# A change to a kernel

A Trainium2 kernel in raw Bass. Each change is traced through the code before it is run; then its result is given, and at the end why.

## The inputs

From the reference program:

~~~python
kernel_name = 'mk_lm_tower_d1_tok_ids1024_r4_835627'
~~~

The reference program's inputs, by name, type and shape:

~~~text
x: int32 [4, 512]
L0_tok_weight: float32 [256, 50257]
L0_tok_bias: float32 [256]
L0_attn_Wq: float32 [256, 128]
L0_attn_Wk: float32 [256, 128]
L0_attn_Wv: float32 [256, 256]
L0_attn_Wgk1: float32 [256, 16]
L0_attn_Wgk2: float32 [16, 128]
L0_attn_bgk2: float32 [128]
L0_attn_Wg: float32 [256, 256]
L0_attn_gnw: float32 [16]
L0_attn_Wo: float32 [256, 256]
L0_ffn_wq: float32 [256, 256]
L0_ffn_wk: float32 [256, 256]
L0_ffn_wv: float32 [256, 256]
L0_ffn_wo: float32 [256, 256]
L0_ffn_w_router: float32 [256, 8]
L0_ffn_wg: float32 [8, 256, 704]
L0_ffn_wu: float32 [8, 256, 704]
L0_ffn_wd: float32 [8, 704, 256]
L0_ffn_g1: float32 [256]
L0_ffn_g2: float32 [256]
~~~

## The kernel

This version passes the check below. Parts that the changes do not touch are left out, as marked.

~~~python
from contextlib import ExitStack
import numpy as np
import concourse.bass as bass
from concourse import mybir
ALU = mybir.AluOpType
ACT = mybir.ActivationFunctionType
AX = mybir.AxisListType
F32 = mybir.dt.float32
F16 = mybir.dt.float16
I32 = mybir.dt.int32
P = 128
B, T, D = 4, 512, 256
KC = D // P
TT = T // P
NT = B * TT
H = 16
DK, DV = 8, 16
HPG, G = 4, 4
LOW = 16
SUB = 64
HD = 16
VW = H * (HD + 1) + 32 - (HD + 1)
ST = 64
X, HID, TOP = 8, 704, 2
HC = [(c * P, min(P, HID - c * P)) for c in range(-(-HID // P))]
XT = (NT * P * TOP + X * (P - 1)) // P
ROWS = XT * P
# ... lines 28 to 30 left out
def shape_constants():
    i = np.arange(P)
    inv = 1.0 / 10000.0 ** (np.arange(0, HD, 2, dtype=np.float32) / HD)
    ang = np.einsum("i,j->ij", np.arange(T, dtype=np.float32), inv)
    cos = np.cos(np.concatenate([ang, ang], -1)).astype(np.float32)
    sin = np.sin(np.concatenate([ang, ang], -1)).astype(np.float32)
    sin[:, :HD // 2] *= -1
    tile = lambda a: np.ascontiguousarray(a.reshape(TT, P, HD).transpose(1, 0, 2).reshape(P, -1))
    gate = np.ones(T, np.float32)
    gate[::SUB] = 0
    rows = H * DK
    e_reset = np.ones((X, NT), np.float32)
    e_reset[:, 0] = 0
    f = lambda a: np.ascontiguousarray(a, np.float32)
    parts = [
        ("ident", f(np.eye(P))),
        ("upto", f(i[:, None] <= i[None, :])),
        ("before", f(i[:, None] < i[None, :])),
        ("ones", f(np.ones((P, P)))),
        ("cos", tile(cos)), ("sin", tile(sin)),
        ("powers", f(np.broadcast_to(np.float32(-0.5), (P, TT * H)))),
# ... lines 52 to 62 stand in the diff
        ("ident16", np.eye(P)),
        ("future_k", np.where(i[None, :] > i[:, None], NEVER, 0)),
        ("future_q", np.where(i[:, None] > i[None, :], NEVER, 0)),
    ]
    return packed(parts), packed(first), packed([(n, a.astype(np.float16)) for n, a in half])
def packed(parts):
# ... lines 69 to 72 left out
    return np.ascontiguousarray(np.concatenate([a for _, a in parts], 1)), where
UNROLL = True
CONST, CONST_FIRST, CONST_HALF = shape_constants()
class Arena:
    def __init__(self, tensor, words):
        self.tensor, self.words, self.at = tensor, words, 0
    def take(self, *shape, dtype=F32):
        n = int(np.prod(shape))
        words = n if dtype != F16 else n // 2
        assert self.at + words <= self.words, (self.at, words, self.words)
        ap = self.tensor[:, self.at:self.at + words]
        self.at += words
        if dtype != F32:
            ap = ap.bitcast(dtype)
        if len(shape) > 1:
            names = "abcd"[:len(shape)]
            ap = ap.rearrange(f"p ({' '.join(names)}) -> p {' '.join(names)}",
                              **{k: v for k, v in zip(names, shape)})
        return ap
def spread(ap, axis, n):
    ap = ap.unsqueeze(axis)
    shape = list(ap.shape)
    shape[axis] = n
    return ap.broadcast_to(shape)
def nds(t):
    return bass.ds(t, 1)
def repeat(eng, n, body):
    if UNROLL:
        for i in range(n):
            body(i)
    else:
        with eng.Fori(0, n) as i:
            body(i)
class Order:
    def __init__(self, eng, sem, base=0):
        self.eng, self.sem, self.base, self.n = eng, sem, base, 0
    def after(self, ins):
        self.n += 1
        ins.then_inc(self.sem, 1)
        self.eng.wait_ge(self.sem, self.base + self.n)
def linear_attention(nc, ctx, s):
    ar = Arena(s.scratch, s.scratch_words)
    xn = ar.take(TT, D)
    xT = ar.take(KC, T)
    z1T = ar.take(T)
    zb = ar.take(T)
    e1 = ar.take(T)
    ls = ar.take(T)
    e_in = ar.take(T)
    e_inv = ar.take(T)
    e_out = ar.take(T)
    qd = ar.take(TT, P)
    qi = ar.take(TT, P)
    qx = ar.take(HPG, TT, P)
    ka = ar.take(TT, P)
# ... lines 128 to 151 stand in the diff
    def _(eng):
        eng.wait_ge(s.ids_in, 16)
        for t in range(NT):
            nc.gpsimd.indirect_dma_start(
                out=s.h[:, t, :], out_offset=None, in_=s.table,
                in_offset=bass.IndirectOffsetOnAxis(ap=s.ids[:, t:t + 1], axis=0),
# ... lines 158 to 247 stand in the diff
                        m = eng.matmul(
                            ps[:, g, :].rearrange("p (j n) -> p j n", j=HPG)[:, :, i * SUB:(i + 1) * SUB],
                            k[32 * g:32 * g + 32, t, :], qx[32 * g:32 * g + 32, :, t, i * SUB:(i + 1) * SUB],
                            start=True, stop=True)
# ... lines 252 to 321 stand in the diff
            eng.tensor_tensor_scan(ls, c("subreset"), zb, 0.0, ALU.mult, ALU.add).then_inc(sem["ls"], 1)
            eng.wait_ge(sem["ls"], b + 1)
            ls_s = ls.rearrange("p (a n) -> p a n", n=SUB)
            eng.tensor_tensor(e_out.rearrange("p (a n) -> p a n", n=SUB),
# ... lines 326 to 332 stand in the diff
            kp = ps[:, 3, :].rearrange("p (t n) -> p t n", n=P)
            lo, hi = slice(0, SUB), slice(SUB, P)
# ... lines 335 to 385 stand in the diff
    n1 = ar.take(TT, D)
    n1T = ar.take(KC, T)
    qk = ar.take(2 * D)
    rot = ar.take(2 * D)
    sq = ar.take(TT, H, ST, dtype=F16)
    sk = ar.take(TT, H, ST, dtype=F16)
    qT = ar.take(H // 2, T, dtype=F16)
    kT = ar.take(H // 2, T, dtype=F16)
# ... lines 394 to 397 left out
    stats, mv, rn = ar.take(TT, 6), ar.take(TT, 2), ar.take(2, TT)
    ssq, r2 = ar.take(TT), ar.take(TT)
    oT = n1T
# ... lines 401 to 404 left out
    PER = 2 * X * KC // B
    heads = n1
    ps, c = s.psum, s.const
    at = {0: 0, 1: 4, 3: 7, 2: 8}
    block_of = lambda kt, qt: at[kt] + qt - kt
    names = ["mv", "rn", "n1", "n1Tp", "n1T", "qkp", "vp", "va", "rope", "hi", "stk", "sTp", "qT", "kT", "mp", "mx",
             "neg", "s2Tp", "q2T", "pp", "exp", "pv", "on", "oTp", "oT", "yp", "g", "ssq", "r2", "n2", "nTp",
             "nT", "lp", "lg", "qkr", "oq", "oqTp", "split", "w0", "w1", "dve", "act", "pool"]
    sem = {n: ctx.enter_context(nc.semaphore("att_" + n)) for n in names}
    block = ctx.enter_context(nc.Block())
    @block.gpsimd
    def _(eng):
        o = Order(eng, sem["pool"])
        def sequence(b):
            eng.wait_ge(sem["mv"], b + 1)
            eng.tensor_scalar(rn[:, 0, :], mv[:, :, 1], 1e-5, None, ALU.add).then_inc(sem["pool"], 1)
            eng.tensor_scalar(rn[:, 1, :], mv[:, :, 1], 1.0 + 1e-6, 1e-11, ALU.mult, ALU.add).then_inc(sem["pool"], 1)
            o.n += 2
            eng.wait_ge(sem["pool"], o.base + o.n)
            rf = rn.rearrange("p a t -> p (a t)")
            eng.tensor_tensor(rf, rf, c("powers")[:, 0:2 * TT], ALU.pow).then_inc(sem["rn"], 1)
            for n in range(PER):
                eng.wait_ge(sem[f"w{n % 2}"], 16 * (b * (PER // 2) + n // 2 + 1))
                w, w16, xk = stage[:, n % 2, :], (s.wg, s.wu)[n % 2], b * (PER // 2) + n // 2
                part = lambda i: w16[:, bass.ds(xk, 1), i, :].rearrange("p a n -> p (a n)")
                o.after(eng.tensor_scalar(w, w, W_SCALE, None, ALU.mult))
                o.after(eng.tensor_copy(part(0), w))
                eng.tensor_tensor(part(1), w, part(0), ALU.subtract).then_inc(sem["split"], 1)
            eng.wait_ge(sem["ssq"], (b + 1) * TT)
            o.after(eng.tensor_scalar(r2, ssq, 1.0 / D, 1e-6, ALU.mult, ALU.add))
            eng.tensor_tensor(r2, r2, c("powers")[:, 0:TT], ALU.pow).then_inc(sem["r2"], 1)
        repeat(eng, B, sequence)
    @block.sync
    def _(eng):
        def sequence(b):
            for n in range(PER):
                if b * PER + n >= 2:
                    eng.wait_ge(sem["split"], b * PER + n - 1)
                w, xk = s.wgu_dram[n % 2], b * (PER // 2) + n // 2
                eng.dma_start(stage[:, n % 2, :], w[bass.ds(xk, 1)].rearrange("a p n -> p (a n)"))\
                   .then_inc(sem[f"w{n % 2}"], 16)
        repeat(eng, B, sequence)
    @block.scalar
    def _(eng):
        o = Order(eng, sem["act"])
        def sequence(b):
            for k in range(KC):
                eng.wait_ge(sem["n1Tp"], b * KC + k + 1)
                eng.activation(n1T[:, k, :], ps[:, k, :], ACT.Copy).then_inc(sem["n1T"], 1)
            for t in range(TT):
                eng.wait_ge(sem["vp"], b * TT + t + 1)
                eng.activation(vh[:, t, :, 0:HD], ps[:, 4 + t % 2, 0:D].rearrange("p (h d) -> p h d", h=H),
                               ACT.Copy).then_inc(sem["va"], 1)
                eng.wait_ge(sem["rope"], b * TT + t + 1)
                hv = lambda a: a.rearrange("p (h d) -> p h d", h=H)
                two = lambda a: a.rearrange("p h (j d) -> p h j d", d=HD)
                eng.activation(two(sq[:, t, :, 0:2 * HD]), spread(hv(qk[:, 0:D]), 2, 2), ACT.Copy, scale=HD ** -0.5)\
                   .then_inc(sem["hi"], 1)
                eng.activation(two(sk[:, t, :, 0:3 * HD])[:, :, 0:3:2, :], spread(hv(qk[:, D:2 * D]), 2, 2), ACT.Copy)\
                   .then_inc(sem["hi"], 1)
# ... lines 465 to 473 left out
            for h in range(H):
# ... lines 475 to 477 left out
                src = ps[:, 3 * (h % 2):3 * (h % 2) + 3, :].rearrange("p a n -> p (a n)")[:, 0:10 * P]
                eng.activation(pT[:, h % 2, :], src, ACT.Exp).then_inc(sem["exp"], 1)
            for k in range(KC):
                eng.wait_ge(sem["oTp"], b * KC + k + 1)
                eng.activation(oT[:, k, :], ps[:, k, :], ACT.Copy).then_inc(sem["oT"], 1)
            for t in range(TT):
                eng.wait_ge(sem["g"], b * 2 + t // 2 + 1)
                eng.activation(rot[:, 0:D], x[:, t, :], ACT.Square, accum_out=ssq[:, t:t + 1]).then_inc(sem["ssq"], 1)
                eng.wait_ge(sem["ssq"], b * TT + t + 1)
            for k in range(KC):
                eng.wait_ge(sem["nTp"], b * KC + k + 1)
                eng.activation(nT[:, k, :], ps[:, 4 + k, :], ACT.Copy).then_inc(sem["nT"], 1)
        repeat(eng, B, sequence)
    @block.tensor
    def _(eng):
        eng.wait_ge(s.att_w_in, s.att_w_n)
        def sequence(b):
# ... lines 495 to 501 left out
            def project(t):
                if t >= 2:
                    eng.wait_ge(sem["qkr"], b * TT + t - 1)
                    eng.wait_ge(sem["va"], b * TT + t - 1)
                for k in range(KC):
                    m = eng.matmul(ps[:, 2 + t % 2, :], n1T[:, k, t * P:(t + 1) * P], s.wqkv[:, k, 0:2 * D],
                                   start=k == 0, stop=k == KC - 1)
                m.then_inc(sem["qkp"], 1)
                for k in range(KC):
                    m = eng.matmul(ps[:, 4 + t % 2, 0:D], n1T[:, k, t * P:(t + 1) * P], s.wqkv[:, k, 2 * D:3 * D],
                                   start=k == 0, stop=k == KC - 1)
                m.then_inc(sem["vp"], 1)
# ... lines 514 to 532 left out
            for t in range(TT):
                for a in range(H // 2):
# ... lines 535 to 537 left out
                    for r in range(2):
                        rows = slice(r * ST, (r + 1) * ST)
# ... lines 540 to 555 left out
            def scores(h):
                rows = slice((h % 2) * ST, (h % 2 + 1) * ST)
# ... lines 558 to 595 left out
            eng.wait_ge(sem["oT"], (b + 1) * KC)
            for t in range(TT):
# ... lines 598 to 600 left out
                if t % 2:
                    m.then_inc(sem["yp"], 1)
# ... lines 603 to 619 left out
    def _(eng):
        eng.wait_ge(s.att_w_in, s.att_w_n - 1)
        o = Order(eng, sem["dve"])
# ... lines 623 to 632 left out
        def sequence(b):
            row = lambda t: s.h[:, nds(b * TT + t), :].rearrange("p a d -> p (a d)")
            for t in range(TT):
                eng.bn_stats(stats[:, t, :], row(t)).then_inc(sem["dve"], 1)
            o.n += TT
            eng.wait_ge(sem["dve"], o.base + o.n)
# ... lines 639 to 643 left out
            m.then_inc(sem["mv"], 1)
            eng.wait_ge(sem["mv"], b + 1)
            eng.wait_ge(sem["dve"], o.base + o.n)
# ... lines 647 to 653 left out
            for t in range(TT):
                eng.wait_ge(sem["qkp"], b * TT + t + 1)
                if t:
                    eng.wait_ge(sem["hi"], b * TT * 2 + 2 * t)
                else:
                    eng.wait_ge(sem["hi"], b * TT * 2)
# ... lines 660 to 667 left out
                eng.tensor_tensor(qk, qk, rot, ALU.add).then_inc(sem["rope"], 1)
                eng.wait_ge(sem["rope"], b * TT + t + 1)
                o.after(eng.memset(sq[:, t, :, 3 * HD:3 * HD + 1], 0.0))
                eng.wait_ge(sem["hi"], (b * TT + t) * 2 + 2)
# ... lines 672 to 701 left out
            for i in range(2):
                eng.wait_ge(sem["yp"], b * 2 + i + 1)
                eng.tensor_tensor(x[:, 2 * i:2 * i + 2, :], x[:, 2 * i:2 * i + 2, :],
                                  ps[:, 2 + i, :].rearrange("p (t d) -> p t d", t=2), ALU.add).then_inc(sem["g"], 1)
            hb = s.h[:, bass.ds(b * TT, TT), :]
# ... lines 707 to 714 left out
            eng.tensor_copy(s.logits[:, bass.ds(b * TT, TT), :],
                            ps[:, 6, 0:TT * X].rearrange("p (t e) -> p t e", e=X)).then_inc(sem["lg"], 1)
        repeat(eng, B, sequence)
def routing(nc, ctx, s):
    ar = Arena(s.scratch, s.scratch_words)
    ar.at = s.wd_words
    stage = ar.take(DQ, DC, D)
    tx = lambda: ar.take(NT, X)
    eq, one1, one2, lg2, both, pref, tot = (tx() for _ in range(7))
# ... lines 724 to 727 left out
    cmp_t, own = ar.take(XT, X), ar.take(XT)
    tiles_i = ar.tensor[:, ar.at:ar.at + X].bitcast(I32)
    ps, c = s.psum, s.const
    names = ["both", "cnt", "slots", "e", "we", "dve", "pad", "wd0", "wd1", "wd2", "hi", "lo"]
    sem = {n: ctx.enter_context(nc.semaphore("route_" + n)) for n in names}
    block = ctx.enter_context(nc.Block())
    @block.vector
    def _(eng):
        o = Order(eng, sem["dve"])
# ... lines 737 to 747 left out
        eng.tensor_tensor(both, one1, one2, ALU.add).then_inc(sem["both"], 1)
        eng.tensor_tensor(w2s, m2, m1, ALU.subtract).then_inc(sem["e"], 1)
# ... lines 750 to 774 left out
        for n in range(X * DQ):
            eng.wait_ge(sem["hi"], n + 1)
            eng.scalar_tensor_tensor(s.wd[:, n * DC:(n + 1) * DC, 1, :], stage[:, n % DQ, :, :], W_SCALE,
                                     s.wd[:, n * DC:(n + 1) * DC, 0, :], ALU.mult, ALU.subtract).then_inc(sem["lo"], 1)
    @block.scalar
    def _(eng):
        eng.wait_ge(sem["e"], 1)
        eng.activation(w2s, w2s, ACT.Exp).then_inc(sem["we"], 1)
        for n in range(X * DQ):
            eng.wait_ge(sem[f"wd{n % DQ}"], 16 * DC * (n // DQ + 1))
            eng.activation(s.wd[:, n * DC:(n + 1) * DC, 0, :], stage[:, n % DQ, :, :], ACT.Copy, scale=W_SCALE)\
               .then_inc(sem["hi"], 1)
    @block.tensor
    def _(eng):
        eng.wait_ge(sem["both"], 1)
        rhs = both.rearrange("p t e -> p (t e)")
        eng.matmul(ps[:, 0, 0:NT * X], c("before"), rhs, start=True, stop=True)
        eng.matmul(ps[:, 1, 0:NT * X], c("ones"), rhs, start=True, stop=True).then_inc(sem["cnt"], 1)
    @block.sync
    def _(eng):
        eng.wait_ge(sem["pad"], 1)
        for n in range(X * DQ):
            x, q = divmod(n, DQ)
            if n >= DQ:
                eng.wait_ge(sem["lo"], n - DQ + 1)
# ... lines 800 to 803 left out
    def _(eng):
# ... lines 805 to 812 left out
def experts(nc, ctx, s):
    ar = Arena(s.scratch, s.scratch_words)
    ar.at = s.wd_words
# ... lines 816 to 818 left out
    xT = ar.take(2, 2, KC, P, dtype=F16)
# ... lines 820 to 822 left out
    ps, c = s.psum, s.const
    names = ["x0", "x1", "xTp", "xTh", "xT", "gp", "sil", "hid", "hTp", "hTh", "lo4", "hT", "yp", "y", "out0", "out1"]
    sem = {n: ctx.enter_context(nc.semaphore("exp_" + n)) for n in names}
    block = ctx.enter_context(nc.Block())
    rows = lambda dram, j: dram[bass.ds(j * P, P), :]
# ... lines 828 to 837 left out
    def _(eng):
        for r in range(2):
            eng.dma_start(xin[:, r, :], rows(s.rows, r)).then_inc(sem[f"x{r}"], 16)
        def tile(j, r, nth, first=False, last=False):
            if not (isinstance(j, int) and j + 2 >= XT):
                eng.wait_ge(sem["xTp"], j + 1)
                eng.dma_start(xin[:, r, :], rows(s.rows, j + 2)).then_inc(sem[f"x{r}"], 16)
            eng.wait_ge(sem["y"], j + 1)
            eng.dma_start(rows(s.results, j), y[:, r, :]).then_inc(sem[f"out{r}"], 16)
# ... lines 847 to 850 left out
    def _(eng):
        def load(r, nth):
# ... lines 853 to 855 left out
            m.then_inc(sem["xTp"], 1)
        def down(j, e, first=False):
# ... lines 858 to 867 left out
            m.then_inc(sem["yp"], 1)
        def expert(j):
            return eng.value_load(s.expert[0:1, bass.ds(j, 1)], min_val=0, max_val=X - 1)
        def tile(j, r, nth, first=False, last=False):
            e = expert(j)
            if first:
                load(0, 1)
            eng.wait_ge(sem["xT"], j + 1)
            for u in range(2):
                if not first:
                    eng.wait_ge(sem["hid"], 2 * j - 1 + u)
                for which, w in enumerate((s.wg, s.wu)):
                    n = 0
                    for k in range(KC):
                        for a, b in PRODUCTS:
                            n += 1
                            m = eng.matmul(ps[:, 2 * u + which, 0:HH], xT[:, r, a, k, :],
                                           w[:, bass.ds(e * KC + k, 1), b, u * HH:(u + 1) * HH]
                                           .rearrange("p a n -> p (a n)"), start=n == 1, stop=n == 3 * KC)
                m.then_inc(sem["gp"], 1)
            if not last:
                load(1 - r, nth)
            if not first:
                down(j - 1, expert(j - 1), first=isinstance(j, int) and j == 1)
            eng.wait_ge(sem["hid"], 2 * j + 2)
            for q, (h0, n) in enumerate(HC):
                m = eng.transpose(ps[0:n, 4 + q // 4, (q % 4) * P:(q % 4 + 1) * P], hid[:, r, h0:h0 + n], c("ident"))
            m.then_inc(sem["hTp"], 1)
            if last:
                down(j, e)
        turns(tile, eng)
    full = HID // P
# ... lines 900 to 902 left out
    def _(eng):
        def x_high(j, r):
            eng.wait_ge(sem["xTp"], j + 1)
            eng.activation(xT[:, r, 0, :, :], ps[:, 6, 0:D].rearrange("p (k n) -> p k n", k=KC), ACT.Copy)\
               .then_inc(sem["xTh"], 1)
        def tile(j, r, nth, first=False, last=False):
            if first:
                x_high(0, 0)
            for u in range(2):
                eng.wait_ge(sem["gp"], 2 * j + u + 1)
                eng.activation(hid[:, r, u * HH:(u + 1) * HH], ps[:, 2 * u, 0:HH], ACT.Silu, scale=1 / W_SCALE)\
                   .then_inc(sem["sil"], 1)
            if not last:
                x_high(j + 1, 1 - r)
            eng.wait_ge(sem["hTp"], j + 1)
            if not first:
                eng.wait_ge(sem["yp"], j)
            eng.activation(hT[:, 0, 0:full, :], chunk(full), ACT.Copy).then_inc(sem["hTh"], 1)
            eng.activation(hT[0:rest, 0, full, :], chunk(full + 1)[0:rest, full, :], ACT.Copy).then_inc(sem["hTh"], 1)
        turns(tile, eng)
    @block.vector
    def _(eng):
        def x_low(j, r):
            eng.wait_ge(sem["xTh"], j + 1)
            eng.tensor_tensor(xT[:, r, 1, :, :], ps[:, 6, 0:D].rearrange("p (k n) -> p k n", k=KC), xT[:, r, 0, :, :],
                              ALU.subtract).then_inc(sem["xT"], 1)
        def result(j, r, stored):
            eng.wait_ge(sem["yp"], j + 1)
# ... lines 931 to 933 left out
        def tile(j, r, nth, first=False, last=False):
            if first:
                x_low(0, 0)
            for u in range(2):
                eng.wait_ge(sem["sil"], 2 * j + u + 1)
                half = hid[:, r, u * HH:(u + 1) * HH]
                eng.scalar_tensor_tensor(half, ps[:, 2 * u + 1, 0:HH], 1 / W_SCALE, half, ALU.mult, ALU.mult)\
                   .then_inc(sem["hid"], 1)
            if not last:
                x_low(j + 1, 1 - r)
            if not first:
                result(j - 1, 1 - r, nth - 2)
            eng.wait_ge(sem["hTh"], 2 * j + 2)
            eng.tensor_tensor(hT[:, 1, 0:full, :], chunk(full), hT[:, 0, 0:full, :], ALU.subtract)\
               .then_inc(sem["lo4"], 1)
            eng.tensor_tensor(hT[0:rest, 1, full, :], chunk(full + 1)[0:rest, full, :], hT[0:rest, 0, full, :],
                              ALU.subtract).then_inc(sem["hT"], 1)
            if last:
                result(j, r, j // 2)
        turns(tile, eng)
def combine(nc, ctx, s, out):
    ar = Arena(s.scratch, s.scratch_words)
    got = ar.take(NT * TOP, D)
    names = ["y"]
    sem = {n: ctx.enter_context(nc.semaphore("comb_" + n)) for n in names}
# ... lines 959 to 963 left out
    def _(eng):
        for t in range(NT):
            for i in range(TOP):
                eng.indirect_dma_start(
                    out=got[:, t * TOP + i, :], out_offset=None, in_=s.results,
                    in_offset=bass.IndirectOffsetOnAxis(ap=s.slots[:, i, t:t + 1], axis=0)).then_inc(back[t], 16)
    @block.vector
    def _(eng):
# ... lines 972 to 979 left out
    def _(eng):
# ... lines 981 to 986 left out
def build(nc, a, out):
    s = Shared()
    with ExitStack() as ctx:
        sb = lambda name, shape, dt=F32: ctx.enter_context(nc.sbuf_tensor(name, shape, dt))
        sem = lambda name: ctx.enter_context(nc.semaphore(name))
        s.psum = ctx.enter_context(nc.psum_tensor("psum", [P, 8, 512], F32))
# ... lines 993 to 995 left out
        s.junk = sb("junk", [P, 4])
# ... lines 997 to 1000 left out
        const = sb("const", [P, CONST[0].shape[1]])
        const_half = sb("const_half", [P, CONST_HALF[0].shape[1]], F16)
# ... lines 1003 to 1005 left out
        s.ids = sb("ids", [P, NT], I32)
        s.table = a["table"]
        s.n2 = sb("n2", [P, NT, D])
        w3 = lambda name, n: sb(name, [P, KC, n])
        early = Arena(s.n2[:, :, :].rearrange("p t d -> p (t d)"), NT * D)
        s.gwq, s.gwk, s.wgk1, s.wvg, s.gwo = (early.take(KC, n) for n in (P, P, LOW, 2 * D, D))
        s.wgk2 = early.take(P)
        s.wg, s.wu = (sb(n, [P, X * KC, 2, HID], F16) for n in ("w_gate", "w_up"))
        s.wd_words = X * len(HC) * D
        s.wd = s.scratch[:, 0:s.wd_words].bitcast(F16).rearrange("p (q a n) -> p q a n", a=2, n=D)
        s.wgu_dram = [a[n].rearrange("x (k p) n -> (x k) p n", p=P) for n in ("wg", "wu")]
        s.wd_dram = a["wd"]
        sem_zero = sem("zero_set")
        s.rows = nc.dram_tensor("rows", [ROWS, D], F32).ap()
        s.results = nc.dram_tensor("results", [ROWS, D], F32).ap()
# ... lines 1021 to 1031 stand in the diff
        s.logits = sb("logits", [P, NT, X])
        s.wqkv, s.wo, s.wr = w3("wqkv", 3 * D), w3("wo", D), w3("wr", X)
        s.g1_t = sb("g1", [P, KC]); s.g1 = s.g1_t[:, :]
        s.g2_t = sb("g2", [P, D]); s.g2 = s.g2_t[:, :]
        s.ident16, s.future_k, s.future_q = (tables[n] for n in ("ident16", "future_k", "future_q"))
        s.att_w_in = sem("att_w_in")
        s.att_w_n = 16 * 7 + 1
        block = nc.Block()
        with block:
            @block.sync
            def _(eng):
                eng.dma_start(s.ids[:, :], a["ids"]).then_inc(s.ids_in, 16)
                for tile, name in ((const[:, :], "const"), (const_first, "const_first"), (const_half[:, :], "const_half")):
                    eng.dma_start(tile, a[name]).then_inc(s.const_in, 16)
                eng.dma_start(s.tok_bias, a["tok_bias"].partition_broadcast(P)).then_inc(s.vec_in, 16)
# ... lines 1047 to 1049 left out
                eng.dma_start(s.wgk1[:, :, :], kc("Wgk1")).then_inc(s.gla_w_in, 16)
                eng.dma_start(s.wgk2[0:LOW, :], a["Wgk2"]).then_inc(s.gla_w_in, 16)
                eng.dma_start(s.wvg[:, :, 0:D], kc("Wv")).then_inc(s.gla_w_in, 16)
                eng.dma_start(s.wvg[:, :, D:2 * D], kc("Wg")).then_inc(s.gla_w_in, 16)
                eng.dma_start(s.gwo[:, :, :], kc("Wo")).then_inc(s.gla_w_in, 16)
                for i, name in enumerate(("wq", "wk", "wv")):
                    eng.dma_start(s.wqkv[:, :, i * D:(i + 1) * D], kc(name)).then_inc(s.att_w_in, 16)
                eng.dma_start(s.wo[:, :, :], kc("wo")).then_inc(s.att_w_in, 16)
                eng.dma_start(s.wr[:, :, :], kc("w_router")).then_inc(s.att_w_in, 16)
# ... lines 1059 to 1065 stand in the diff
            def _(eng):
# ... lines 1067 to 1074 stand in the diff
            softmax_attention(nc, stage, s)
        with ExitStack() as stage:
            routing(nc, stage, s)
        with ExitStack() as stage:
            experts(nc, stage, s)
        with ExitStack() as stage:
            combine(nc, stage, s, out)
def kernel(**inputs):
    import concourse.bacc as bacc
    from concourse.bass_utils import run_bass_kernel_spmd as run
    src = {
        "ids": inputs["x"].reshape(NT, P).T,
        "table": inputs["L0_tok_weight"].T,
        "tok_bias": inputs["L0_tok_bias"],
        "const": CONST[0],
        "const_first": CONST_FIRST[0],
        "const_half": CONST_HALF[0],
    }
    for n in ("Wq", "Wk", "Wv", "Wgk1", "Wgk2", "bgk2", "Wg", "gnw", "Wo"):
        src[n] = inputs["L0_attn_" + n]
# ... lines 1095 to 1100 stand in the diff
    for name, v in src.items():
        v = np.ascontiguousarray(v)
        arrays["in_" + name] = v
        aps[name] = nc.dram_tensor("in_" + name, list(v.shape), mybir.dt.from_np(v.dtype), kind="ExternalInput").ap()
    out = nc.dram_tensor("out_y", [NT * P, D], F32, kind="ExternalOutput").ap()
    build(nc, aps, out)
    r = run(nc, [arrays], core_ids=[0])
    return r.results[0]["out_y"].reshape(B, T, D)
~~~

## The check

Each version is built for the chip and then run in the instruction-level simulator with its race detector on. The run must end, and the outputs must be finite and agree with the reference within bounds. A version can fail by a data race, a semaphore race, a deadlock, NaN or inf, wrong values, a read of memory that it has not written, or a refusal by the build. The simulator fills memory that was never written with NaN and refuses most reads of bytes that still belong to an earlier tile.

## Change 1, to the kernel above

~~~diff
--- before.py
+++ after.py
@@ -52,11 +52,14 @@
         ("rank8", f(np.broadcast_to(X - np.arange(X), (P, X)))),
         ("ereset", f(np.broadcast_to(e_reset.reshape(-1), (P, X * NT)))),
         ("xreset", f(np.broadcast_to(np.float32([0] + [1] * (X - 1)), (P, X)))),
+        ("eps", f(np.full((P, 1), 1e-5))),
         ("tileno", f(np.broadcast_to(np.arange(XT), (P, XT)))),
     ]
+    heads = i // DV
     first = [
         ("subreset", f(np.broadcast_to(gate, (P, T)))),
         ("headblock", f(np.arange(rows)[:, None] // DK == np.arange(H * DV)[None, :] // DV)),
+        ("headmean", f((heads[:, None] == heads[None, :]) / DV)),
         ("headmask", f((np.arange(rows)[:, None] // DK) % HPG == np.arange(HPG)[None, :])),
     ]
     half = [
@@ -128,24 +131,23 @@
     kb = ar.take(TT, P)
     ks = ar.take(TT, P)
     ksT = ar.take(TT, P)
-    vg = ar.take(TT, 2 * D)
+    vz = ar.take(TT, H // 2, 4, DV)
     att = ar.take(2, HPG, P)
-    state = ar.take(D)
+    state = ar.take(2, D)
     dstate = ar.take(D)
     dec = ar.take(TT)
-    th = ar.take(D)
-    sq = ar.take(D)
-    og = ar.take(TT, D)
-    ogT = xT
+    th = e_out
+    sg = ar.take(KC, T)
+    ogT = ar.take(KC, T)
     stats = ar.take(TT, 6)
     mv = ar.take(TT, 2)
     rstd = ar.take(TT)
-    ms = ar.take(H)
-    rms = ar.take(H)
     ps, c = s.psum, s.const
-    names = ["h", "mv", "rstd", "xn", "xTp", "xT", "z1p", "z1", "gkp", "qp", "kp", "vgp", "vg", "zb", "lsig",
-             "ls", "dout", "exps", "kst", "qx", "ksTp", "ksT", "ap", "att", "sp", "sadd", "op", "sq", "th", "ms",
-             "rms", "og", "ogTp", "ogT", "yp", "y", "dve", "act", "pool", "zeros"]
+    oT = lambda k: ps[:, 4 + k, :]
+    v_of = lambda t: vz[:, t, :, 0:4:3, :]
+    names = ["h", "mv", "rstd", "xn", "xTp", "xT", "z1p", "z1", "gkp", "qp", "kp", "vp", "v", "gp", "th", "sg", "zb",
+             "lsig", "ls", "dout", "exps", "kst", "qx", "ksTp", "ksT", "ap", "att", "used", "sp", "sadd", "oT", "sq",
+             "msp", "ln", "rinv", "og", "yp", "dve", "act", "pool"]
     sem = {n: ctx.enter_context(nc.semaphore("gla_" + n)) for n in names}
     block = ctx.enter_context(nc.Block())
     @block.gpsimd
@@ -158,90 +160,110 @@
             ).then_inc(s.rows_in[t // TT], 16)
         eng.wait_ge(s.const_in, 48)
         o = Order(eng, sem["pool"])
-        def sequence(b):
+        for b in range(B):
             eng.wait_ge(sem["mv"], b + 1)
+            if b:
+                eng.wait_ge(sem["xn"], b * TT)
             o.after(eng.tensor_scalar(rstd, mv[:, :, 1], 1e-5, None, ALU.add))
             eng.tensor_tensor(rstd, rstd, c("powers")[:, 0:TT], ALU.pow).then_inc(sem["rstd"], 1)
-            for t in range(TT):
-                eng.wait_ge(sem["ms"], b * TT + t + 1)
-                o.after(eng.tensor_scalar(rms, ms, 1.0 / DV, 1e-5, ALU.mult, ALU.add))
-                eng.tensor_tensor(rms, rms, c("powers")[:, 0:H], ALU.pow).then_inc(sem["rms"], 1)
-                eng.wait_ge(sem["rms"], b * TT + t + 1)
-        repeat(eng, B, sequence)
     @block.scalar
     def _(eng):
+        eng.wait_ge(s.const_in, 48)
         o = Order(eng, sem["act"])
-        def sequence(b):
+        def x_and_low_rank(b):
             for k in range(KC):
                 eng.wait_ge(sem["xTp"], b * KC + k + 1)
                 eng.activation(xT[:, k, :], ps[:, k, :], ACT.Copy).then_inc(sem["xT"], 1)
             eng.wait_ge(sem["z1p"], b + 1)
-            eng.activation(z1T[0:LOW, :], ps[0:LOW, 4, :], ACT.Copy).then_inc(sem["z1"], 1)
-            for t in range(TT):
-                eng.wait_ge(sem["vgp"], b * TT + t + 1)
-                eng.activation(vg[:, t, :], ps[:, 6 + t % 2, :], ACT.Copy).then_inc(sem["vg"], 1)
+            eng.activation(z1T[0:LOW, :], ps[0:LOW, 6, :], ACT.Copy).then_inc(sem["z1"], 1)
+        def decays(b):
             eng.wait_ge(sem["zb"], b + 1)
             o.after(eng.activation(e1, zb, ACT.Abs))
             o.after(eng.activation(e1, e1, ACT.Exp, scale=-1.0))
             eng.activation(e1, e1, ACT.Ln, bias=1.0).then_inc(sem["lsig"], 1)
+            for t in range(TT):
+                eng.wait_ge(sem["vp"], b * 2 + t // 2 + 1)
+                eng.activation(v_of(t), ps[:, t // 2, t % 2 * D:(t % 2 + 1) * D].rearrange(
+                    "p (a j d) -> p a j d", j=2, d=DV), ACT.Copy).then_inc(sem["v"], 1)
             eng.wait_ge(sem["ls"], b + 1)
             eng.activation(e_in, ls, ACT.Exp, scale=1.0 / 16).then_inc(sem["exps"], 1)
             eng.activation(e_inv, ls, ACT.Exp, scale=-1.0 / 16).then_inc(sem["exps"], 1)
             eng.wait_ge(sem["dout"], b + 1)
             eng.activation(e_out, e_out, ACT.Exp, scale=1.0 / 16).then_inc(sem["exps"], 1)
             eng.wait_ge(sem["ksTp"], b + 1)
-            eng.activation(ksT, ps[:, 6, :].rearrange("p (t n) -> p t n", t=TT), ACT.Copy).then_inc(sem["ksT"], 1)
-            for t in range(TT):
-                eng.wait_ge(sem["op"], b * TT + t + 1)
-                if t:
-                    eng.wait_ge(sem["ms"], b * TT + t)
+            eng.activation(ksT, ps[:, 0, :].rearrange("p (t n) -> p t n", t=TT), ACT.Copy).then_inc(sem["ksT"], 1)
+            for k in range(KC):
+                eng.wait_ge(sem["gp"], b * KC + k + 1)
+                if k:
+                    eng.wait_ge(sem["sg"], b * KC + k)
                 else:
-                    eng.wait_ge(sem["ms"], b * TT)
-                eng.activation(sq, ps[:, 4 + t % 2, 0:D], ACT.Square).then_inc(sem["sq"], 1)
-                eng.wait_ge(sem["og"], b * TT + t)
-                eng.activation(th, vg[:, t, D:2 * D], ACT.Tanh, scale=0.5).then_inc(sem["th"], 1)
-            for k in range(KC):
-                eng.wait_ge(sem["ogTp"], b * KC + k + 1)
-                eng.activation(ogT[:, k, :], ps[:, k, :], ACT.Copy).then_inc(sem["ogT"], 1)
-        repeat(eng, B, sequence)
+                    eng.wait_ge(sem["kst"], b + 1)
+                eng.activation(th, ps[:, 6 + k, :], ACT.Tanh, scale=0.5).then_inc(sem["th"], 1)
+        def one_over_rms(b):
+            for k in range(KC):
+                eng.wait_ge(sem["msp"], b * KC + k + 1)
+                eng.activation(ogT[:, k, :], ps[:, 2 + k, :], ACT.Ln, bias=c("eps")).then_inc(sem["ln"], 1)
+            for k in range(KC):
+                eng.wait_ge(sem["ln"], b * KC + k + 1)
+                eng.activation(ogT[:, k, :], ogT[:, k, :], ACT.Exp, scale=-0.5).then_inc(sem["rinv"], 1)
+        x_and_low_rank(0)
+        for b in range(B):
+            decays(b)
+            for k in range(KC):
+                eng.wait_ge(sem["oT"], b + 1)
+                if b:
+                    eng.wait_ge(sem["yp"], b * 2)
+                eng.activation(ogT[:, k, :], oT(k), ACT.Square).then_inc(sem["sq"], 1)
+            if b + 1 < B:
+                x_and_low_rank(b + 1)
+            one_over_rms(b)
     @block.tensor
     def _(eng):
         eng.wait_ge(s.const_in, 48)
-        def sequence(b):
+        def transposes(b):
             for k in range(KC):
                 for t in range(TT):
                     if k == 0:
                         eng.wait_ge(sem["xn"], b * TT + t + 1)
                     m = eng.transpose(ps[:, k, t * P:(t + 1) * P], xn[:, t, k * P:(k + 1) * P], c("ident"))
                 m.then_inc(sem["xTp"], 1)
+        def project(bank, w, n, name):
+            for k in range(KC):
+                m = eng.matmul(ps[0:n, bank, :], w[:, k, :], xT[:, k, :], start=k == 0, stop=k == KC - 1)
+            m.then_inc(sem[name], 1)
+        def gate_projections(b):
             eng.wait_ge(s.gla_w_in, s.gla_w_n)
             eng.wait_ge(sem["xT"], (b + 1) * KC)
-            def project(bank, w, n, name):
-                for k in range(KC):
-                    m = eng.matmul(ps[0:n, bank, :], w[:, k, :], xT[:, k, :], start=k == 0, stop=k == KC - 1)
-                m.then_inc(sem[name], 1)
-            project(4, s.wgk1, LOW, "z1p")
+            project(6, s.wgk1, LOW, "z1p")
+        def projections(b):
+            eng.wait_ge(sem["z1"], b + 1)
+            eng.matmul(ps[:, 7, :], s.wgk2[0:LOW, :], z1T[0:LOW, :], start=True, stop=True).then_inc(sem["gkp"], 1)
+            if b:
+                eng.wait_ge(sem["ln"], b * KC)
             project(2, s.gwq, P, "qp")
             project(3, s.gwk, P, "kp")
-            eng.wait_ge(sem["z1"], b + 1)
-            eng.matmul(ps[:, 5, :], s.wgk2[0:LOW, :], z1T[0:LOW, :], start=True, stop=True).then_inc(sem["gkp"], 1)
-            for t in range(TT):
-                if t >= 2:
-                    eng.wait_ge(sem["vg"], b * TT + t - 1)
+            for t in range(TT):
                 for k in range(KC):
-                    m = eng.matmul(ps[:, 6 + t % 2, :], xT[:, k, t * P:(t + 1) * P], s.wvg[:, k, :],
-                                   start=k == 0, stop=k == KC - 1)
-                m.then_inc(sem["vgp"], 1)
-            eng.wait_ge(sem["vg"], (b + 1) * TT)
+                    m = eng.matmul(ps[:, t // 2, t % 2 * D:(t % 2 + 1) * D], xT[:, k, t * P:(t + 1) * P],
+                                   s.wvg[:, k, 0:D], start=k == 0, stop=k == KC - 1)
+                if t % 2:
+                    m.then_inc(sem["vp"], 1)
+            project(6, s.wvg[:, :, D:D + P], P, "gp")
+            eng.wait_ge(sem["zb"], b + 1)
+            project(7, s.wvg[:, :, D + P:2 * D], P, "gp")
+        def chunks(b):
+            eng.wait_ge(sem["v"], (b + 1) * TT)
             eng.wait_ge(sem["kst"], b + 1)
             for t in range(TT):
-                m = eng.transpose(ps[:, 6, t * P:(t + 1) * P], ks[:, t, :], c("ident"))
+                m = eng.transpose(ps[:, 0, t * P:(t + 1) * P], ks[:, t, :], c("ident"))
             m.then_inc(sem["ksTp"], 1)
             eng.wait_ge(sem["qx"], b + 1)
             eng.wait_ge(sem["ksT"], b + 1)
+            if b:
+                eng.wait_ge(sem["h"], b * 2)
             for t in range(TT):
                 def scores(g):
-                    n = (t * G + g)
+                    n = t * G + g
                     if t:
                         eng.wait_ge(sem["att"], b * TT * G + n - G + 1)
                     for i, k in enumerate((ka, kb)):
@@ -252,70 +274,88 @@
                     m.then_inc(sem["ap"], 1)
                 scores(0)
                 scores(1)
-                ob = ps[:, 4 + t % 2, 0:D]
-                if t >= 2:
-                    eng.wait_ge(sem["og"], b * TT + t - 1)
-                if t:
-                    eng.wait_ge(sem["sadd"], b * (TT - 1) + t)
-                    eng.matmul(ob, qi[:, t, :], state, start=True, stop=True, skip_group_check=True)
                 if t < TT - 1:
-                    eng.matmul(ps[:, 7, 0:D], ksT[:, t, :], vg[:, t, 0:D], start=True, stop=True).then_inc(sem["sp"], 1)
+                    if t == 0:
+                        eng.wait_ge(sem["sg"], (b + 1) * KC)
+                    eng.matmul(ps[:, 7, 0:D], ksT[:, t, :], v_of(t), start=True, stop=True).then_inc(sem["sp"], 1)
+                cols = slice(t * P, (t + 1) * P)
                 for g in range(G):
                     eng.wait_ge(sem["att"], b * TT * G + t * G + g + 1)
                     for j in range(HPG):
-                        h = g * HPG + j
-                        m = eng.matmul(ob[:, h * DV:(h + 1) * DV], att[:, g % 2, j, :], vg[:, t, h * DV:(h + 1) * DV],
-                                       start=t == 0, stop=True, skip_group_check=True)
-                    m.then_inc(sem["y"], 1)
+                        pair = (g * HPG + j) // 2
+                        rows = slice(32 * (pair % 4), 32 * (pair % 4) + 32)
+                        m = eng.matmul(ps[rows, 4 + pair // 4, cols],
+                                       vz[:, t, pair, 2 * (j % 2):2 * (j % 2) + 2, :].rearrange("p a d -> p (a d)"),
+                                       att[:, g % 2, j, :], start=j % 2 == 0, stop=True, skip_group_check=True)
+                    m.then_inc(sem["used"], 1)
                     if g + 2 < G:
                         scores(g + 2)
-                eng.wait_ge(sem["y"], b * TT * G + t * G + G)
-                eng.sem_inc(sem["op"], 1)
-            for k in range(KC):
-                for t in range(TT):
-                    if k == 0:
-                        eng.wait_ge(sem["og"], b * TT + t + 1)
-                    m = eng.transpose(ps[:, k, t * P:(t + 1) * P], og[:, t, k * P:(k + 1) * P], c("ident"))
-                m.then_inc(sem["ogTp"], 1)
-            eng.wait_ge(sem["ogT"], (b + 1) * KC)
+                if t:
+                    eng.wait_ge(sem["sadd"], b * (TT - 1) + t)
+                    for k in range(KC):
+                        m = eng.matmul(ps[:, 4 + k, cols], state[:, t % 2, k * P:(k + 1) * P], qi[:, t, :],
+                                       start=False, stop=True, skip_group_check=True)
+            m.then_inc(sem["oT"], 1)
+        def mean_squares(b):
+            for k in range(KC):
+                eng.wait_ge(sem["sq"], b * KC + k + 1)
+                eng.matmul(ps[:, 2 + k, :], c("headmean"), ogT[:, k, :], start=True, stop=True)\
+                   .then_inc(sem["msp"], 1)
+        def outputs(b):
+            eng.wait_ge(sem["og"], (b + 1) * KC)
             for t in range(TT):
                 for k in range(KC):
-                    m = eng.matmul(ps[:, 2 + t // 2, (t % 2) * D:(t % 2 + 1) * D], ogT[:, k, t * P:(t + 1) * P],
+                    m = eng.matmul(ps[:, 4 + t // 2, (t % 2) * D:(t % 2 + 1) * D], ogT[:, k, t * P:(t + 1) * P],
                                    s.gwo[:, k, :], start=k == 0, stop=k == KC - 1)
                 if t % 2:
                     m.then_inc(sem["yp"], 1)
-            eng.wait_ge(sem["h"], (b + 1) * 2)
-        repeat(eng, B, sequence)
+        transposes(0)
+        gate_projections(0)
+        projections(0)
+        for b in range(B):
+            chunks(b)
+            eng.wait_ge(sem["att"], (b + 1) * TT * G)
+            if b + 1 < B:
+                transposes(b + 1)
+            mean_squares(b)
+            if b + 1 < B:
+                gate_projections(b + 1)
+                projections(b + 1)
+            outputs(b)
     @block.vector
     def _(eng):
         eng.wait_ge(s.const_in, 48)
-        eng.memset(ka[:, :, SUB:P], 0.0).then_inc(sem["zeros"], 1)
-        eng.wait_ge(sem["zeros"], 1)
+        o = Order(eng, sem["dve"])
+        o.after(eng.memset(ka[:, :, SUB:P], 0.0))
+        o.after(eng.memset(vz[:, :, :, 1:3, :], 0.0))
         eng.wait_ge(s.vec_in, s.vec_n)
-        o = Order(eng, sem["dve"])
-        def sequence(b):
-            hb = s.h[:, bass.ds(b * TT, TT), :]
+        def moments(b):
+            hb = s.h[:, b * TT:(b + 1) * TT, :]
             eng.wait_ge(s.rows_in[b], 16 * TT)
             o.after(eng.tensor_tensor(hb, hb, spread(s.tok_bias, 1, TT), ALU.add))
             for t in range(TT):
-                eng.bn_stats(stats[:, t, :], s.h[:, bass.ds(b * TT + t, 1), :].rearrange("p a d -> p (a d)"))\
-                   .then_inc(sem["dve"], 1)
-                o.n += 1
-            eng.wait_ge(sem["dve"], o.base + o.n)
+                eng.bn_stats(stats[:, t, :], s.h[:, b * TT + t, :]).then_inc(sem["dve"], 1)
+            o.n += TT
+            eng.wait_ge(sem["dve"], o.n)
             for t in range(TT):
                 m = eng.bn_aggr(mv[:, t, :], stats[:, t, :])
                 if t < TT - 1:
                     m.then_inc(sem["dve"], 1)
-                    o.n += 1
-            eng.wait_ge(sem["dve"], o.base + o.n)
+            o.n += TT - 1
+            eng.wait_ge(sem["dve"], o.n)
             m.then_inc(sem["mv"], 1)
+        def layernorm(b):
             eng.wait_ge(sem["mv"], b + 1)
             eng.wait_ge(sem["rstd"], b + 1)
-            for t in range(TT):
-                eng.tensor_scalar(xn[:, t, :], s.h[:, bass.ds(b * TT + t, 1), :].rearrange("p a d -> p (a d)"),
-                                  mv[:, t, 0:1], rstd[:, t:t + 1], ALU.subtract, ALU.mult).then_inc(sem["xn"], 1)
+            if b:
+                eng.wait_ge(sem["xTp"], b * KC)
+            for t in range(TT):
+                eng.tensor_scalar(xn[:, t, :], s.h[:, b * TT + t, :], mv[:, t, 0:1], rstd[:, t:t + 1],
+                                  ALU.subtract, ALU.mult).then_inc(sem["xn"], 1)
+        def gate_bias(b):
             eng.wait_ge(sem["gkp"], b + 1)
-            eng.tensor_scalar(zb, ps[:, 5, :], s.bgk2, None, ALU.add).then_inc(sem["zb"], 1)
+            eng.tensor_scalar(zb, ps[:, 7, :], s.bgk2, None, ALU.add).then_inc(sem["zb"], 1)
+        def queries_and_keys(b):
             eng.wait_ge(sem["zb"], b + 1)
             eng.wait_ge(sem["lsig"], b + 1)
             o.after(eng.scalar_tensor_tensor(zb, zb, 0.0, e1, ALU.min, ALU.subtract))
@@ -326,7 +366,7 @@
                               ls_s[:, :, SUB - 1:SUB].broadcast_to([P, T // SUB, SUB]), ls_s,
                               ALU.subtract).then_inc(sem["dout"], 1)
             ei, ev, eo = (x.rearrange("p (t n) -> p t n", n=P) for x in (e_in, e_inv, e_out))
-            eng.wait_ge(sem["exps"], (b + 1) * 3)
+            eng.wait_ge(sem["exps"], b * 3 + 2)
             eng.wait_ge(sem["qp"], b + 1)
             o.after(eng.scalar_tensor_tensor(qd, ps[:, 2, :].rearrange("p (t n) -> p t n", n=P), DK ** -0.5, ei,
                                              ALU.mult, ALU.mult))
@@ -335,51 +375,74 @@
             eng.wait_ge(sem["kp"], b + 1)
             o.after(eng.tensor_tensor(ka[:, :, lo], kp[:, :, lo], ev[:, :, lo], ALU.mult))
             o.after(eng.tensor_tensor(kb[:, :, hi], kp[:, :, hi], ev[:, :, hi], ALU.mult))
+            eng.wait_ge(sem["exps"], (b + 1) * 3)
             o.after(eng.tensor_tensor(kb[:, :, lo], kp[:, :, lo], eo[:, :, lo], ALU.mult))
             o.after(eng.tensor_tensor(ks[:, :, hi], kp[:, :, hi], eo[:, :, hi], ALU.mult))
             eng.tensor_tensor(ks[:, :, lo], kb[:, :, lo], ei[:, :, P - 1:P].broadcast_to([P, TT, SUB]),
                               ALU.mult).then_inc(sem["kst"], 1)
-            o.after(eng.tensor_copy(qi[:, :, lo], qd[:, :, lo]))
-            o.after(eng.tensor_tensor(qi[:, :, hi], qd[:, :, hi], ei[:, :, SUB - 1:SUB].broadcast_to([P, TT, SUB]),
-                                      ALU.mult))
-            o.after(eng.tensor_tensor(dec.unsqueeze(2), ei[:, :, SUB - 1:SUB], ei[:, :, P - 1:P], ALU.mult))
+            eng.wait_ge(sem["kst"], b + 1)
             for j in range(HPG):
                 m = eng.tensor_scalar(qx[:, j, :, :], qd, c("headmask")[:, j:j + 1], None, ALU.mult)
                 if j < HPG - 1:
                     o.after(m)
             m.then_inc(sem["qx"], 1)
+            o.after(eng.tensor_copy(qi[:, :, lo], qd[:, :, lo]))
+            o.after(eng.tensor_tensor(qi[:, :, hi], qd[:, :, hi], ei[:, :, SUB - 1:SUB].broadcast_to([P, TT, SUB]),
+                                      ALU.mult))
+            o.after(eng.tensor_tensor(dec.unsqueeze(2), ei[:, :, SUB - 1:SUB], ei[:, :, P - 1:P], ALU.mult))
+        def gate(b):
+            for k in range(KC):
+                eng.wait_ge(sem["th"], b * KC + k + 1)
+                eng.scalar_tensor_tensor(sg[:, k, :], th, 1.0, ps[:, 6 + k, :], ALU.add, ALU.mult)\
+                   .then_inc(sem["sg"], 1)
+                eng.wait_ge(sem["sg"], b * KC + k + 1)
+        def chunks(b):
             for t in range(TT):
                 for g in range(G):
                     n = t * G + g
                     eng.wait_ge(sem["ap"], b * TT * G + n + 1)
                     if n >= 2:
-                        eng.wait_ge(sem["y"], b * TT * G + n - 1)
+                        eng.wait_ge(sem["used"], b * TT * G + n - 1)
                     eng.tensor_tensor(att[:, g % 2, :, :], ps[:, g, :].rearrange("p (j n) -> p j n", j=HPG),
                                       spread(c("upto"), 1, HPG), ALU.mult).then_inc(sem["att"], 1)
                     if g == 1 and t < TT - 1:
                         eng.wait_ge(sem["sp"], b * (TT - 1) + t + 1)
-                        own = dstate if t else state
+                        own = dstate if t else state[:, 1, :]
                         m = eng.tensor_tensor(own, ps[:, 7, 0:D], c("headblock"), ALU.mult)
                         if t:
                             o.after(m)
-                            m = eng.scalar_tensor_tensor(state, state, dec[:, t:t + 1], dstate, ALU.mult, ALU.add)
+                            m = eng.scalar_tensor_tensor(state[:, (t + 1) % 2, :], state[:, t % 2, :],
+                                                         dec[:, t:t + 1], dstate, ALU.mult, ALU.add)
                         m.then_inc(sem["sadd"], 1)
                         eng.wait_ge(sem["sadd"], b * (TT - 1) + t + 1)
-                eng.wait_ge(sem["sq"], b * TT + t + 1)
-                eng.tensor_reduce(ms, sq.rearrange("p (h d) -> p h d", h=H), AX.X, ALU.add).then_inc(sem["ms"], 1)
-                eng.wait_ge(sem["th"], b * TT + t + 1)
-                o.after(eng.scalar_tensor_tensor(og[:, t, :], th, 1.0, vg[:, t, D:2 * D], ALU.add, ALU.mult))
-                o.after(eng.tensor_tensor(og[:, t, :], og[:, t, :], s.gnw_half, ALU.mult))
-                eng.wait_ge(sem["rms"], b * TT + t + 1)
-                hv = lambda a: a.rearrange("p (h d) -> p h d", h=H)
-                o.after(eng.tensor_tensor(hv(og[:, t, :]), hv(og[:, t, :]), spread(rms, 2, DV), ALU.mult))
-                eng.tensor_tensor(og[:, t, :], ps[:, 4 + t % 2, 0:D], og[:, t, :], ALU.mult).then_inc(sem["og"], 1)
+                if b + 1 < B and t == 1:
+                    moments(b + 1)
+                if b + 1 < B and t == 2:
+                    layernorm(b + 1)
+        def normalise(b):
+            for k in range(KC):
+                eng.wait_ge(sem["rinv"], b * KC + k + 1)
+                o.after(eng.scalar_tensor_tensor(ogT[:, k, :], oT(k), s.gnw_half, ogT[:, k, :], ALU.mult, ALU.mult))
+                eng.tensor_tensor(ogT[:, k, :], ogT[:, k, :], sg[:, k, :], ALU.mult).then_inc(sem["og"], 1)
+        def add_outputs(b):
             for i in range(2):
                 eng.wait_ge(sem["yp"], b * 2 + i + 1)
-                hh = s.h[:, bass.ds(b * TT + 2 * i, 2), :]
-                eng.tensor_tensor(hh, hh, ps[:, 2 + i, :].rearrange("p (t d) -> p t d", t=2),
+                hh = s.h[:, b * TT + 2 * i:b * TT + 2 * i + 2, :]
+                eng.tensor_tensor(hh, hh, ps[:, 4 + i, :].rearrange("p (t d) -> p t d", t=2),
                                   ALU.add).then_inc(sem["h"], 1)
-        repeat(eng, B, sequence)
+        moments(0)
+        layernorm(0)
+        gate_bias(0)
+        for b in range(B):
+            queries_and_keys(b)
+            gate(b)
+            if b:
+                add_outputs(b - 1)
+            chunks(b)
+            if b + 1 < B:
+                gate_bias(b + 1)
+            normalise(b)
+        add_outputs(B - 1)
 def softmax_attention(nc, ctx, s):
     ar = Arena(s.scratch, s.scratch_words)
     x = ar.take(TT, D)
@@ -1021,11 +1084,11 @@
         s.slots, s.expert = sb("slots", [P, TOP, NT], I32), sb("expert", [P, XT], I32)
         w_choice = sb("w_choice", [P, TOP, NT]); s.w = w_choice[:, :, :]
         s.rows_out, s.rows_zeroed = sem("rows_out"), sem("rows_zeroed")
-        s.tok_bias, s.gnw_half, zero = (early.take(D) for _ in range(3))
+        s.tok_bias, zero = (early.take(D) for _ in range(2))
         const_first = early.take(CONST_FIRST[0].shape[1])
         table_views(const_first, CONST_FIRST)
         s.bgk2_t = sb("bgk2", [P, 1]); s.bgk2 = s.bgk2_t[:, :]
-        gnw = sb("gnw", [P, DV])
+        s.gnw_t = sb("gnw", [P, 1]); s.gnw_half = s.gnw_t[:, :]
         s.ids_in, s.const_in, s.gla_w_in, s.vec_in = sem("ids_in"), sem("const_in"), sem("gla_w_in"), sem("vec_in")
         s.rows_in = [sem(f"rows_in{b}") for b in range(B)]
         s.gla_w_n, s.vec_n = 16 * 7, 16 * 3 + 1
@@ -1059,7 +1122,7 @@
                 eng.dma_start(s.g1, a["g1"]).then_inc(s.att_w_in, 16)
                 eng.dma_start(s.g2, a["g2"].partition_broadcast(P)).then_inc(s.att_w_in, 16)
                 eng.dma_start(s.bgk2, a["bgk2"]).then_inc(s.vec_in, 16)
-                eng.dma_start(gnw[:, :], a["gnw"].partition_broadcast(P)).then_inc(s.vec_in, 16)
+                eng.dma_start(s.gnw_half, a["gnw"]).then_inc(s.vec_in, 16)
                 eng.wait_ge(sem_zero, 1)
                 eng.dma_start(s.rows.rearrange("(j p) d -> p j d", p=P), spread(zero, 1, XT)).then_inc(s.rows_zeroed, 16)
             @block.vector
@@ -1067,8 +1130,7 @@
                 eng.memset(s.junk[:, :], 0.0)
                 eng.memset(zero, 0.0).then_inc(sem_zero, 1)
                 eng.wait_ge(s.vec_in, 48)
-                eng.tensor_scalar(s.gnw_half.rearrange("p (h d) -> p h d", h=H), spread(gnw[:, :], 1, H), 0.5, None,
-                                  ALU.mult).then_inc(s.vec_in, 1)
+                eng.tensor_scalar(s.gnw_half, s.gnw_half, 0.5, None, ALU.mult).then_inc(s.vec_in, 1)
         with ExitStack() as stage:
             linear_attention(nc, stage, s)
         with ExitStack() as stage:
@@ -1095,6 +1157,7 @@
     for n in ("wq", "wk", "wv", "wo", "w_router", "g1", "g2", "wg", "wu", "wd"):
         src[n] = inputs["L0_ffn_" + n]
     src["g1"] = src["g1"].reshape(KC, P).T
+    src["gnw"] = np.tile(src["gnw"], P // DV).reshape(P, 1)
     src["bgk2"] = src["bgk2"].reshape(P, 1)
     nc = bacc.Bacc("TRN2", target_bir_lowering=False, num_devices=1)
     arrays, aps = {}, {}
~~~

### Trace

1. Diff in order.
- Constants: `eps` [P,1] joins `const`; `headmean` [128,128] joins `const_first`.
- Buffers: `vg` becomes `vz` [4,8,4,16]; `state` gets two slots; `th` aliases `e_out`; `sg` and a separate `ogT` appear; `og`, `sq`, `ms`, `rms` go.
- Pool: of the per-batch arithmetic only `rstd` remains, with a new `xn` wait.
- Scalar: v copies, tanh, Square, Ln and Exp; the next batch's `x_and_low_rank` precedes `one_over_rms`.
- Tensor: batches overlap; o is produced transposed in banks 4 and 5, mean squares in 2 and 3, gate in 6 and 7.
- Vector: `moments` and `layernorm` of b+1 sit inside `chunks(b)`; `add_outputs(b-1)` follows `gate(b)`.
- Build: `gnw` becomes a [P,1] column.

2. Constants and space. The early arena holds 2208 weight words, 512 for `tok_bias` and `zero`, and 512+256+128+4=900 of `const_first`: 3620 of 4096. The linear attention scratch reaches 10752 words up to `ksT`, then 2048+1024+512+256+4+1024+1024+36, making 16680, which is 736 more than before. `scratch_words` is in left-out lines; the expert weights alone take 12288 of that region, and the softmax stage's visible buffers come to a similar size. The limit cannot be formed here.

3. `gnw`. The DMA fills [128,1] from `np.tile(src["gnw"], P // DV)`, so partition p holds gnw[p%16]. Three DMAs give 48, the halving adds one, and `vec_n` is 49. Every row r of `oT(k)` is feature k*128+r, so r%16 is the right index. Scalar now waits `const_in` 48 before using `eps`.

4. Does the o layout come out right? For h=g*4+j, pair=h//2, the rows are 32*(pair%4) and the bank is 4+pair//4. h=0: bank 4 rows 0-31, weights slots 0,1 = [v,0]. h=1: slots 2,3 = [0,v]. h=15: pair 7, bank 5, rows 96-127, upper half. `0:4:3` picks slots 0 and 3, and `vz[:, :, :, 1:3, :]` is zeroed before `moments(0)`, which leads through `xn` to every tensor read. Stationary vz [key,32] against att [key,query] gives [feature,query], as wanted. A start at 96 is a legal column tile, and the four column tiles may share a bank.

5. Do the start flags spoil sums? The Trainium skill's PSUM page says a starting matmul clears written bits for the whole bank in only the quadrants it writes, and leaves the data. At t=1, h=0 starts quadrant 0 of bank 4, clearing bits for t=0 columns that are already final. h=1 adds on set bits. After g=3 all four quadrants of both banks have bits set on this t's columns, so the state product with `start=False` adds. At t=0 no state product is issued. The last trip t=3 behaves the same. The result holds.

6. State slots. t=0 writes slot 1; t=1 reads slot 1 and writes slot 0; t=2 reads 0 and writes 1; t=3 reads 1. Overwriting slot 1 at t=2 needs t=1's read finished: vector waits for `sp` of t=2, raised by a matmul behind that read, and matmuls complete in program order. Waits `b*(TT-1)+t` give 1, 2, 3 for b=0, all met. Is bank 7 rewritten at t=1 before vector has read it? Tensor already saw att 4; vector raises att 3 only after its `sadd` wait, so the read is over.

7. `qi` and `dec` are now written after `qx`. Could the state matmul read an old `qi`? It waits `sadd`, which vector raises in `chunks`, behind the `o.after` waits on `qi`. Overwriting `qi` in b+1 follows `normalise(b)`, whose `rinv` wait leads back to `oT`. Both directions are ordered.

8. Banks 0-3. `transposes(b+1)` waits att (b+1)*16, so vector is done with 0-3. V products overwrite 0 and 1 after `xT` has reached (b+1)*KC. The key transposes overwrite 0 after all `v`. `mean_squares` takes 2 and 3 after att; `qp`/`kp` of b+1 wait `ln` (b+1)*KC. Scores wait `qx` and `ksT`; `qx` lies behind the `kst` wait, hence behind every read of 2 and 3.

9. Banks 4-7. Square reads 4,5 after `oT`; normalise reads after `rinv`, so scalar and vector do not overlap; `outputs` waits `og`; the next chunk waits `h` b*2. Bank 6: z1 is read, then `gp` follows the `z1` wait; the next z1p follows the `sg` wait made at t=0. Bank 7: `gp` k=1 waits `zb`, `sp` waits `sg` (b+1)*KC, and the next gkp follows `sadd` b*3+3. Tanh of half k+1 waits `sg` of half k.

10. SBUF reuse. `th` overwrites `e_out` after `kst`, which follows both readers of `e_out`. `ogT`: Square waits `yp` b*2; Ln waits `msp` of that half; Exp waits `ln`; vector waits `rinv`. `vz` of b+1 is written after scalar has waited `oT` b+1. `xn` of b+1 waits `xTp`; `rstd` waits `xn`. `att` slots at n=0,1 of the next batch lie behind `oT` via `rinv`. `sg` is overwritten by the engine that read it, with many completed waits between.

11. Deadlock. For b=0: vector chunks give `xn` 8; tensor transposes; mean squares need Square, which needs only `oT` 1; z1p leads to z1, gkp, then `gate_bias(1)`. Tensor's `ln` 2 wait is fed by scalar after z1. `gp` k=1 needs `zb` 2, issued by vector before `normalise(0)`. Then `og` 2 lets outputs run. For b=1: kst, ksTp, ksT, tanh, gate, `add_outputs(0)`, `h` 2, scores; `yp` 2 precedes tensor's chunks(1). For b=3 nothing is prefetched and the final `add_outputs(3)` waits `yp` 8, which arrives. No cycle appears.

12. Operands. `v_of(t)` as moving operand has three free dims, 256 elements, against a flat 256-column output. The skill does not say whether shapes must agree dimension by dimension; the element order (pair, j, d) equals feature order. Normalise and gate each take one PSUM tensor. The [P,1] bias and scalar are legal pointer operands.

13. Arithmetic. `headmean` averages 16 rows of one head; Ln with eps then Exp(-0.5) gives the inverse root; (tanh(g/2)+1)*g times half gnw gives silu times weight. Values match the old formula.

14. No fault was found. The riskiest new access is the state product accumulating over all quadrants after per-quadrant starts; it closes because it is issued after g=3 with `start=False`. Remaining doubts are the hidden scratch size and the moving operand's shape. The forecast is that the version passes.

Verdict before the run: it passes the check (chance of passing: 83 in 100).

### Result

The version passed the check.

## Why change 1 passed

A near version failed with a data race:

~~~text
PsumBankConflict: PSUM bank conflict (core 0): Activation READ(psum) and the earlier PE WRITE(psum) both use PSUM bank 0, partitions 0-31, and nothing orders them: the earlier instruction is PE instruction #19 and engine Activation is only synchronized with PE instructions through #17.
Prior Instruction I-383 :  PE Matmult out=[dt.float32@psum_set+256:[[4096, 128], [1, 256]]] in=[dt.float32@n2_set+1056:[[4096, 128], [1, 256]], dt.float32@scratch_set+1664:[[17536, 128], [1, 128]]] start_tensor_calc=False stop_tensor_calc=True tile_size=(128, 128) tile_position=(0, 0)  update:S[gla_vp]++1
[cut]
~~~

From that version to this one:

~~~diff
--- before.py
+++ after.py
@@ -183,5 +183,5 @@
             eng.activation(e1, e1, ACT.Ln, bias=1.0).then_inc(sem["lsig"], 1)
             for t in range(TT):
-                eng.wait_ge(sem["vp"], b * TT + t + 1)
+                eng.wait_ge(sem["vp"], b * 2 + t // 2 + 1)
                 eng.activation(v_of(t), ps[:, t // 2, t % 2 * D:(t % 2 + 1) * D].rearrange(
                     "p (a j d) -> p a j d", j=2, d=DV), ACT.Copy).then_inc(sem["v"], 1)
@@ -247,5 +247,6 @@
                     m = eng.matmul(ps[:, t // 2, t % 2 * D:(t % 2 + 1) * D], xT[:, k, t * P:(t + 1) * P],
                                    s.wvg[:, k, 0:D], start=k == 0, stop=k == KC - 1)
-                m.then_inc(sem["vp"], 1)
+                if t % 2:
+                    m.then_inc(sem["vp"], 1)
             project(6, s.wvg[:, :, D:D + P], P, "gp")
             eng.wait_ge(sem["zb"], b + 1)
~~~

The tightest place is the packing of two v products into one PSUM bank: `ps[:, t // 2, t % 2 * D:(t % 2 + 1) * D]` puts t=0,1 in bank 0 and t=2,3 in bank 1. ScalarE copies each half into `vz`. Here tensor raises `vp` only `if t % 2`, and scalar waits `b * 2 + t // 2 + 1`: for b=0 that is 1, 1, 2, 2. Every copy therefore starts after both products of its bank, and while bank 0 is read tensor writes bank 1.

The near version raised `vp` for every t and waited `b * TT + t + 1`. The copy of t=0 could start after one product, while tensor still wrote t=1. The message names that writer: `psum_set+256` is columns 256-511 of bank 0, `scratch_set+1664` is `xT` at k=1, t=1 (1024+512+128), and `start_tensor_calc=False` is k=1. Each t takes two matmuls, so PE #17 is t=0 at k=1, which raised the first `vp`. The activation read, synchronized only through it, is therefore the t=0 copy, since the t=1 copy would have waited for #19.

The deciding rule, on the PSUM page and reported by the race check in the message, is that two engines may not touch the same bank and quadrant at once, even in disjoint columns. After the copies, `sem["v"]` at `(b + 1) * TT` guards bank 0 against the key transposes.

On a chip. No chip run of this version is shown, and a pass in the simulator leaves that open.

The trace in hindsight. The forecast was right. Steps 8 and 9 decided it by walking the banks, yet step 8 has a gap: it orders the v products after `xT` and the key transposes after `v`, but never asks whether the copy of t=0 can overlap the product of t=1 in the same bank, which is the near version's fault. Step 14 ranked the state accumulation as the riskiest access instead.

Step 2 rested on a left-out `scratch_words`. The near version's message prints a scratch row of 17536 words, above the 16680 counted. The pass settles that doubt and step 12's about the moving operand's shape, as far as the builder and simulator go.

To carry over. When a change packs several matmul outputs into one PSUM bank and quadrant, check that the consumer's semaphore counts the last write to that bank and quadrant rather than the last write to the columns it reads, or that tensor waits for the consumer's read before its next write there.
